# A change to a kernel

A Trainium2 kernel in raw Bass for eight cores. Each change is traced through the code before it is run; then its result is given, and at the end why.

## The inputs

From the reference program:

~~~python
kernel_name = 'mk_recurrent_d1_jaxref_1024_42da5b'
def setup_inputs(seed: int = 0):
    np.random.seed(seed)
    _w = jnp.asarray
    def _L0_attn_setup():
        import jax, jax.numpy as jnp
        import numpy as np
        DIM_IN, DIM_OUT, DIM_INNER = (1024, 1024, 512)
        key = jax.random.key(seed)
        k1, k2, k3, k4 = jax.random.split(key, 4)
        x = jax.random.normal(k1, (4, 2048, DIM_IN), dtype=jnp.float32)
        w_qkv = jax.random.uniform(k2, (DIM_INNER * 3, DIM_IN), dtype=jnp.float32, minval=-1.0, maxval=1.0) / np.sqrt(DIM_IN)
        w_out = jax.random.uniform(k3, (DIM_OUT, DIM_INNER), dtype=jnp.float32, minval=-1.0, maxval=1.0) / np.sqrt(DIM_INNER)
        b_out = jax.random.uniform(k4, (DIM_OUT,), dtype=jnp.float32, minval=-1.0, maxval=1.0) / np.sqrt(DIM_INNER)
        return {'x': x, 'w_qkv': w_qkv, 'w_out': w_out, 'b_out': b_out}
    _L0_attn_in = _L0_attn_setup()
    def _L0_ffn_setup():
        import jax, jax.numpy as jnp
        import numpy as np
        DIM = 1024
        HIDDEN = 3072
        SCALE = 1.0 / 127.0
        def _dequant(w_int, dtype):
            return w_int.astype(dtype) * jnp.asarray(SCALE, dtype)
        key = jax.random.key(seed)
        k_x, k_g, k_u, k_d = jax.random.split(key, 4)
        x = jax.random.normal(k_x, (4, 2048, DIM), dtype=jnp.float32)
        w_gate = jax.random.randint(k_g, (HIDDEN, DIM), -127, 128, dtype=jnp.int32)
        w_up = jax.random.randint(k_u, (HIDDEN, DIM), -127, 128, dtype=jnp.int32)
        w_down = jax.random.randint(k_d, (DIM, HIDDEN), -127, 128, dtype=jnp.int32)
        return {'x': x, 'w_gate': w_gate, 'w_up': w_up, 'w_down': w_down}
    _L0_ffn_in = _L0_ffn_setup()
    _d = {
        "L0_attn_x": _L0_attn_in["x"],
        "L0_attn_w_qkv": _L0_attn_in["w_qkv"],
        "L0_attn_w_out": _L0_attn_in["w_out"],
        "L0_attn_b_out": _L0_attn_in["b_out"],
        "L0_ffn_w_gate": _L0_ffn_in["w_gate"],
        "L0_ffn_w_up": _L0_ffn_in["w_up"],
        "L0_ffn_w_down": _L0_ffn_in["w_down"],
    }
    _x0 = _d["L0_attn_x"]
    _d["L0_attn_x"] = jax.random.normal(jax.random.fold_in(jax.random.key(seed), 1), (8, 2048, 1024), dtype=_x0.dtype)
    del _x0
    return _d
~~~

## The kernel

This version passes the check below. Parts that the changes do not touch are left out, as marked.

~~~python
import math
import contextlib
import numpy as np
import concourse.bass as bass
import concourse.mybir as mybir
import concourse.bass_utils as _bu
from concourse.bass_utils import run_bass_kernel_spmd
F32 = mybir.dt.float32
FP16 = mybir.dt.float16
I32 = mybir.dt.int32
AF = mybir.ActivationFunctionType
ALU = mybir.AluOpType
AX = mybir.AxisListType
T = 2048
D = 1024
DQ = 512
HID = 3072
NT = T // 128
KD = D // 128
KQ = DQ // 128
EPS = 1e-5
C_ATT = 1.0 / math.sqrt(DQ)
C127 = 1.0 / 127.0
C127SQ = 1.0 / (127.0 * 127.0)
NEG = -1.0e30
SA = 64.0
SP = 16.0
SG = 1.0 / 16.0
SD = 64.0
SH = 1.0 / 512.0
ENGINES = ("sy", "gp", "te", "ve", "se")
A11, A12, A22, S1, S2, S3, S4 = range(7)
LEFT = {1: A11, 2: A12, 3: S4, 4: A22, 5: S1, 6: S2, 7: S3}
B11, B12, B21, B22 = range(4)
T1, T2, T3, N4 = range(4)
RIGHT = {1: ("b", B11), 2: ("b", B21), 3: ("b", B22), 4: ("t", N4),
         5: ("t", T1), 6: ("t", T2), 7: ("t", T3)}
NTB = 4
NCELL = 6
CELL_STEPS = [("g", 1), ("g", 6), ("g", 5), ("u", 1), ("u", 6), ("u", 5), ("g", 2),
              ("g", 3), ("g", 7), ("u", 2), ("u", 3), ("u", 7), ("g", 4), ("u", 4)]
DOWN_STEPS = [1, 6, 5, 2, 7, 3, 4]
NSLOT = NCELL * len(CELL_STEPS) + NCELL * len(DOWN_STEPS)
NGRP = NSLOT // 2
RING = 11
class Queues:
    def __init__(self):
        self.ops = {e: [] for e in ENGINES}
        self.cnt = {}
        self.seen = {e: {} for e in ENGINES}
    def sem(self, name):
        self.cnt[name] = 0
    def wait(self, eng, *toks):
        for tok in toks:
            if tok is None:
                continue
            sem, val = tok
            assert 0 < val <= self.cnt[sem], (eng, tok, self.cnt[sem])
            if self.seen[eng].get(sem, 0) < val:
                self.seen[eng][sem] = val
                self.ops[eng].append(("w", sem, val))
    def op(self, eng, fn, inc=True):
        sem = {"te": "pe", "ve": "ve", "se": "se", "gp": "gp"}[eng]
        self.ops[eng].append(("c", fn, sem if inc else None, 1))
        if not inc:
            return None
        self.cnt[sem] += 1
        return (sem, self.cnt[sem])
    def dma(self, eng, out, in_, sem):
        self.ops[eng].append(("c", lambda e: e.dma_start(out=out, in_=in_), sem, 16))
        self.cnt[sem] += 16
        return (sem, self.cnt[sem])
    def tok(self, sem):
        return (sem, self.cnt[sem])
def build_program():
    nc = bass.Bass("TRN2", target_bir_lowering=False)
    x_d = nc.dram_tensor("x", [T, D], F32, kind="ExternalInput")
    wqkvT_d = nc.dram_tensor("wqkvT", [D, 3 * DQ], F32, kind="ExternalInput")
    woutT_d = nc.dram_tensor("woutT", [DQ, D], F32, kind="ExternalInput")
    brow_d = nc.dram_tensor("brow", [1, D], F32, kind="ExternalInput")
    wprep_d = nc.dram_tensor("wprep", [3 * NCELL, 128, 4, 1024], I32, kind="ExternalInput")
    ident_d = nc.dram_tensor("ident", [128, 128], F32, kind="ExternalInput")
    mask_d = nc.dram_tensor("mask", [128, 128], F32, kind="ExternalInput")
    out_d = nc.dram_tensor("out", [T, D], F32, kind="ExternalOutput")
    sscr_d = nc.dram_tensor("sscr", [T, D], F32)
    xs_d = nc.dram_tensor("xs_scr", [8, 128, 2, 7, 4, 128], FP16)
    wst_d = nc.dram_tensor("wst_scr", [128, NSLOT, 1024], FP16)
    off = [16896]
    def place(name, shape, dtype, at=None):
        nbytes = int(np.prod(shape[1:])) * mybir.dt.size(dtype)
        o = off[0] if at is None else at
        o = (o + 31) // 32 * 32
        t = nc.alloc_sbuf_tensor_at(name, list(shape), dtype, offset=o)
        off[0] = max(off[0], o + nbytes)
        assert off[0] <= 229200, (name, off[0])
        return t.ap()
    ident = place("identf", [128, 128], F32)
    maskt = place("maskt", [128, 128], F32)
    bbc_off = (off[0] + 31) // 32 * 32
    b_bc = place("b_bc", [128, D], F32)
    brow = place("brow_s", [1, D], F32, at=bbc_off)
    ones1 = place("ones1", [1, 128], F32)
    st12 = place("st12", [128, 2, 12], F32)
    mv = place("mv", [128, 2, 2], F32)
    stdv = place("stdv", [128, 2], F32)
    inv = place("inv", [128, 2], F32)
    negmi = place("negmi", [128, 2], F32)
    negmax = place("negmax", [128, 1], F32)
    negcm = place("negcm", [128, 1], F32)
    rsum = place("rsum", [128, 1], F32)
    invr = place("invr", [128, 1], F32)
    epsb = place("epsb", [128, 1], F32)
    base = (off[0] + 31) // 32 * 32
    def at(kb):
        return base + int(kb * 1024)
    xnT = (place("xnT_hi", [128, NT, KD, 128], FP16, at=at(0)),
           place("xnT_lo", [128, NT, KD, 128], FP16, at=at(32)))
    qT = (place("qT_hi", [128, KQ, T], FP16, at=at(64)), place("qT_lo", [128, KQ, T], FP16, at=at(80)))
    kT = (place("kT_hi", [128, KQ, T], FP16, at=at(96)), place("kT_lo", [128, KQ, T], FP16, at=at(112)))
    vtk = (place("v_hi", [128, NT, DQ], FP16, at=at(128)), place("v_lo", [128, NT, DQ], FP16, at=at(144)))
    sfp = place("s_fp", [128, 4, 512], F32, at=at(72))
    ssp = place("s_sp", [128, 2, 4, 512], FP16, at=at(88))
    wvf = place("wvf", [128, KD, DQ], F32, at=at(96))
    wvh = place("wvh", [128, KD, DQ], FP16, at=at(112))
    wvl = place("wvl", [128, KD, DQ], FP16, at=at(120))
    R3 = 160
    xt = place("xt", [128, 2, D], F32, at=at(R3))
    xnsc = place("xnsc", [128, 2, D], F32, at=at(R3 + 8))
    pfull = place("pfull", [128, T], F32, at=at(R3))
    pT = (place("pT_hi", [128, NT, 128], FP16, at=at(R3 + 8)),
          place("pT_lo", [128, NT, 128], FP16, at=at(R3 + 12)))
    wqf = place("wqf", [128, 2, KD, 128], F32, at=at(R3 + 16))
    wqh = place("wqh", [128, 2, KD, 128], FP16, at=at(R3 + 24))
    wql = place("wql", [128, 2, KD, 128], FP16, at=at(R3 + 28))
    wo = (place("wo_hi", [128, KQ, D], FP16, at=at(R3 + 16)),
          place("wo_lo", [128, KQ, D], FP16, at=at(R3 + 24)))
    oaT = (place("oaT_hi", [128, KQ, 128], FP16, at=at(R3 + 33)),
           place("oaT_lo", [128, KQ, 128], FP16, at=at(R3 + 34)))
    oaf = place("oaf", [128, DQ], F32, at=at(R3 + 35))
    stl = place("stl", [128, D], F32, at=at(R3 + 37))
    wof = [place("wof_st", [128, D], F32, at=at(R3 + 37)),
           place("wof_st2", [128, D], F32, at=at(R3 + 33))]
    sbf = place("sbf", [128, KD, 128], F32, at=at(R3 + 33))
    pb = [place(f"pb{i}", [128, 4, 1024], FP16, at=at(28 + 8 * i)) for i in range(2)]
    tbuf = [place(f"tb{i}", [128, 4, 1024], FP16, at=at(44 + 8 * i)) for i in range(2)]
    xs = place("xs", [128, 2, 2, 7, 4, 128], FP16, at=at(0))
    ring_at = [28 + 4 * i for i in range(9)] + [64, 68]
    ring = [place(f"ring{i}", [128, 2, 1024], FP16, at=at(ring_at[i])) for i in range(RING)]
    fh = place("fh", [128, 7, 512], F32, at=at(72))
    g_s1 = place("g_s1", [128, 512], F32, at=at(86))
    g_s15 = place("g_s15", [128, 512], F32, at=at(88))
    g_u2 = place("g_u2", [128, 512], F32, at=at(90))
    g_c11 = place("g_c11", [128, 512], F32, at=at(92))
    u_s1 = place("u_s1", [128, 512], F32, at=at(94))
    hA = (place("hA_hi", [128, 7, 12, 256], FP16, at=at(96)),
          place("hA_lo", [128, 7, 12, 256], FP16, at=at(138)))
    u_s15 = place("u_s15", [128, 512], F32, at=at(180))
    u_u2 = place("u_u2", [128, 512], F32, at=at(182))
    d_s1 = [place(f"d_s1{i}", [128, 512], F32, at=at(184 + 2 * i)) for i in range(2)]
    d_g = [place(f"d_g{i}", [128, 512], F32, at=at(188 + 2 * i)) for i in range(2)]
    sx = [place(f"sx{i}", [128, 2, 512], F32, at=at(192 + 4 * i)) for i in range(2)]
    d_u2 = [fh[:, 3], fh[:, 4]]
    d_s15 = [fh[:, 5], fh[:, 6]]
    ps = nc.alloc_psum_tensor("ps", [128, 4096], F32).ap()
    psA = ps[:, 0:2048]
    psB = ps[:, 2048:3072]
    psC = ps[:, 3072:4096]
    def bank(b):
        return ps[:, b * 512:(b + 1) * 512]
    k = Queues()
    sems = (["pe", "ve", "se", "gp", "dC", "dX0", "dX1", "dWq0", "dWq1", "dWv", "dWo", "dS",
             "dP0", "dP1", "dQ0", "dQ1", "dZ0", "dZ1", "dXS", "dL0", "dL1"]
            + [f"dO{i}" for i in range(8)]
            + [f"rg{i}" for i in range(RING)])
    for s in sems:
        k.sem(s)
    def copy(eng, out, in_, scale=None):
        if eng == "se":
            if scale is None:
                return k.op("se", lambda e: e.activation(out, in_, AF.Copy))
            return k.op("se", lambda e: e.activation(out, in_, AF.Copy, scale=scale))
        return k.op("ve", lambda e: e.tensor_copy(out, in_))
    def tt(out, a, b, op):
        return k.op("ve", lambda e: e.tensor_tensor(out, a, b, op))
    def stt(out, a, sc, b, op0, op1):
        return k.op("ve", lambda e: e.scalar_tensor_tensor(out, a, sc, b, op0, op1))
    def mm(out, lhsT, rhs, start, stop, inc=False, shared=False):
        return k.op("te", lambda e: e.matmul(out, lhsT, rhs, start=start, stop=stop,
                                             skip_group_check=shared), inc=inc)
    def mm_group(out, terms):
        n = len(terms)
        tok = None
        for j, (lhsT, rhs) in enumerate(terms):
            tok = mm(out, lhsT, rhs, j == 0, j == n - 1, inc=(j == n - 1))
        return tok
    def three(a, b):
        return [(a[0], b[0]), (a[0], b[1]), (a[1], b[0])]
    k.dma("sy", ident, ident_d.ap(), "dC")
    k.dma("sy", maskt, mask_d.ap(), "dC")
    t_const = k.dma("sy", brow, brow_d.ap(), "dC")
    k.op("ve", lambda e: e.memset(ones1, 1.0))
    t_ones = k.op("ve", lambda e: e.memset(epsb, EPS))
    k.wait("te", t_const, t_ones)
    for n in range(2):
        t_b = mm(psB[:, n * 512:(n + 1) * 512], ones1, brow[:, n * 512:(n + 1) * 512], True, True, inc=(n == 1))
    k.wait("ve", t_b)
    ve_bbc = copy("ve", b_bc, psB)
    x_r = x_d.ap().rearrange("(i p) d -> i p d", p=128)
    wq_r = wqkvT_d.ap().rearrange("(c p) e -> p c e", p=128)
    order = []
    for z in range(8):
# ... lines 212 to 225 left out
    def wq_load(mi):
        if mi >= 2:
            k.wait("sy", wsplit[mi - 2])
        wq_tok[mi] = k.dma("sy", wqf[:, mi % 2], wq_r[:, :, mi * 128:(mi + 1) * 128], f"dWq{mi % 2}")
    def w_split(mi):
        k.wait("ve", wq_tok[mi])
        if mi >= 2:
            k.wait("ve", wuse[mi - 2])
        t = k.op("ve", lambda e: e.tensor_scalar_mul(wqh[:, mi % 2], wqf[:, mi % 2], SA))
        k.wait("ve", t)
        wsplit[mi] = stt(wql[:, mi % 2], wqf[:, mi % 2], SA, wqh[:, mi % 2], ALU.mult, ALU.subtract)
    def wv_split(lo, hi):
        k.wait("ve", t_wv)
        t = k.op("ve", lambda e: e.tensor_scalar_mul(wvh[:, lo:hi], wvf[:, lo:hi], SA))
        k.wait("ve", t)
        return stt(wvl[:, lo:hi], wvf[:, lo:hi], SA, wvh[:, lo:hi], ALU.mult, ALU.subtract)
    def next_bank():
        b = qk_rr[0] % 4
        qk_rr[0] += 1
        k.wait("te", *qk_free.get(b, ()))
        return b
    def evac_split(b, src, dst_hi, dst_lo, before=()):
        k.wait("se", k.tok("pe"), *before)
        t = copy("se", dst_hi, src)
        k.wait("ve", t, *before)
        qk_free[b] = (tt(dst_lo, src, dst_hi, ALU.subtract),)
    def v_group(hh, tc, ready):
        k.wait("te", ready, t_wvs)
        b = next_bank()
        cols = slice(hh * 256, (hh + 1) * 256)
        terms = []
        for kc in range(KD):
            terms += three([xnT[0][:, tc, kc], xnT[1][:, tc, kc]], [wvh[:, kc, cols], wvl[:, kc, cols]])
        src = bank(b)[:, 0:256]
        mm_group(src, terms)
        evac_split(b, src, vtk[0][:, tc, cols], vtk[1][:, tc, cols])
    def qk_group(mi, n, ready, before=()):
        k.wait("te", ready, wsplit[mi])
        b = next_bank()
        terms = []
        for kc in range(KD):
            terms += three([wqh[:, mi % 2, kc], wql[:, mi % 2, kc]],
                           [xnT[0][:, 4 * n:4 * n + 4, kc], xnT[1][:, 4 * n:4 * n + 4, kc]])
        mm_group(bank(b), terms)
        dst = qT if mi < 4 else kT
        cols = slice(n * 512, (n + 1) * 512)
        evac_split(b, bank(b), dst[0][:, mi % 4, cols], dst[1][:, mi % 4, cols], before)
    wq_load(0)
    wq_load(1)
    def ln_chain(i):
# ... lines 276 to 288 left out
        t = k.op("ve", lambda e: e.tensor_scalar(negmi[:, p:p + 1], mv[:, p, 0:1], inv[:, p:p + 1], -1.0,
                                                 ALU.mult, ALU.mult))
# ... lines 291 to 295 left out
        if i + 2 < NT:
            k.wait("sy", se_ln[i])
            x_tok[i + 2] = k.dma("sy", xt[:, p], x_r[order[i + 2]], f"dX{p}")
    spill_tok = [None]
    def xn_evac_even(i):
        j = order[i]
        for half in range(2):
            cs = slice(4 * half, 4 * half + 4)
            src = psC[:, half * 512:(half + 1) * 512].rearrange("p (c n) -> p c n", c=4)
            k.wait("se", pe_tr_half[i][half])
            t = copy("se", xnT[0][:, j, cs], src)
            k.wait("ve", t)
            xn_evac[i] = tt(xnT[1][:, j, cs], src, xnT[0][:, j, cs], ALU.subtract)
    def xn_evac_odd(i):
# ... lines 310 to 320 left out
        lo, hi = psC[:, 0:512], psC[:, 512:1024]
# ... lines 322 to 327 left out
        t2 = tt(sfp[:, 1], sfp[:, 0], lo, ALU.subtract)
        k.wait("ve", t2)
        t4 = tt(sfp[:, 3], hi, sfp[:, 1], ALU.subtract)
        ps_free[i - 1] = t4
# ... lines 332 to 336 left out
        for hl in range(2):
            k.wait("gp", xn_evac[i - 1])
            k.dma("gp", xs_d.ap()[z, :, hl, 0:2], xnT[hl][:, z].rearrange("p (a c) n -> p a c n", a=2), f"dZ{z % 2}")
            k.wait("gp", xn_evac[i])
            k.dma("gp", xs_d.ap()[z, :, hl, 2], xnT[hl][:, j, 4:8], f"dZ{z % 2}")
            k.wait("gp", t_lo)
            spill_tok[0] = k.dma("gp", xs_d.ap()[z, :, hl, 3:7],
                                 ssp[:, hl].rearrange("p s (c n) -> p s c n", c=4), f"dZ{z % 2}")
# ... lines 345 to 350 left out
    for i in range(NT):
        k.wait("te", se_ln[i])
        pst = psC if i % 2 == 0 else psB
        if i == 1:
            k.wait("te", ve_bbc)
        if i >= 2:
            k.wait("te", ps_free[i - 2], xn_evac[i - 2])
        halves = []
        for half in range(2):
# ... lines 360 to 391 left out
    for mi in range(2, 8):
# ... lines 393 to 397 left out
        if mi + 2 < 8:
            wq_load(mi + 2)
    p1_done = (k.tok("ve"), k.tok("se"))
    pe_qkv = k.tok("pe")
    k.wait("gp", k.tok("dZ0"), k.tok("dZ1"), pe_qkv)
    for pr in range(2):
        xs_tok = k.dma("gp", xs[:, pr], xs_d.ap()[pr], "dXS")
    NUNIT = 3 * NCELL
    st_tok = [None] * NUNIT
    ld_tok = [None] * NUNIT
    def prep_load(u):
        if u >= 2:
            k.wait("gp", st_tok[u - 2])
        ld_tok[u] = k.dma("gp", pb[u % 2], wprep_d.ap()[u], f"dP{u % 2}")
    def prep_slot(u, pr):
        kind, c = u // NCELL, u % NCELL
        if kind == 2:
            return NCELL * len(CELL_STEPS) + NCELL * DOWN_STEPS.index(pr) + c
        return len(CELL_STEPS) * c + CELL_STEPS.index(("gu"[kind], pr))
    def prep_unit(u):
        b, t_ = pb[u % 2], tbuf[u % 2]
        k.wait("ve", ld_tok[u])
        if u >= 2:
            k.wait("ve", st_tok[u - 2])
        a1 = tt(t_[:, T1], b[:, B12], b[:, B11], ALU.subtract)
        tt(t_[:, T3], b[:, B22], b[:, B12], ALU.subtract)
        k.wait("ve", a1)
        a2 = tt(t_[:, T2], b[:, B22], t_[:, T1], ALU.subtract)
        k.wait("ve", a2)
        a4 = tt(t_[:, N4], b[:, B21], t_[:, T2], ALU.subtract)
        k.wait("sy", ld_tok[u], a4)
        for pr in range(1, 8):
            where, j = RIGHT[pr]
            src = (b if where == "b" else t_)[:, j]
            st_tok[u] = k.dma("sy", wst_d.ap()[:, prep_slot(u, pr)], src, f"dQ{u % 2}")
        if u + 2 < NUNIT:
            prep_load(u + 2)
    prep_load(0)
    prep_load(1)
    se_exp = [None] * NT
    ptr_done = [None] * NT
    pe_sc = [None] * NT
    tr_free = [p1_done, p1_done, None]
    stl_done = None
    stl_b4 = None
    tile_order = []
    for z in range(NT // 2):
        tile_order += [z, NT - 1 - z]
    pos = {g: z for z, g in enumerate(tile_order)}
    def nxt(i):
        return tile_order[pos[i] + 1] if pos[i] + 1 < NT else None
    def prv(i):
        return tile_order[pos[i] - 1] if pos[i] else None
    def scores(i):
        ncols = (i + 1) * 128
        if prv(i) is None:
            k.wait("te", *p1_done)
        else:
            k.wait("te", se_exp[prv(i)])
        qi = slice(i * 128, (i + 1) * 128)
        for b in range((ncols + 511) // 512):
            nb = min(512, ncols - b * 512)
            kj = slice(b * 512, b * 512 + nb)
            terms = []
            for kc in range(KQ):
                terms += three([qT[0][:, kc, qi], qT[1][:, kc, qi]], [kT[0][:, kc, kj], kT[1][:, kc, kj]])
            pe_sc[i] = mm_group(psA[:, b * 512:b * 512 + nb], terms)
    def softprep(j):
        ncols = (j + 1) * 128
        dg = psA[:, j * 128:(j + 1) * 128]
        k.wait("ve", pe_sc[j])
        t = tt(dg, dg, maskt, ALU.add)
        k.wait("ve", t)
        if prv(j) is not None:
            k.wait("ve", se_exp[prv(j)])
        t = k.op("ve", lambda e: e.reduce_max(negmax, psA[:, 0:ncols], axis=AX.X, negate=True))
        k.wait("ve", t)
        t = k.op("ve", lambda e: e.tensor_scalar_mul(negcm, negmax, C_ATT / (SA * SA)))
        k.wait("se", t)
        if prv(j) is not None:
            k.wait("se", ptr_done[prv(j)], invr_tok[0])
        se_exp[j] = k.op("se", lambda e: e.activation(pfull[:, 0:ncols], psA[:, 0:ncols], AF.Exp, bias=negcm,
                                                      scale=C_ATT / (SA * SA), accum_out=rsum))
    invr_tok = [None]
    scores(tile_order[0])
    softprep(tile_order[0])
    wo_r = woutT_d.ap().rearrange("(c p) o -> p c o", p=128)
    wo_lo = [None] * KQ
    for hw in range(KQ):
        if hw >= 2:
            k.wait("se", wo_lo[hw - 2])
        t = k.dma("se", wof[hw % 2], wo_r[:, hw], "dWo")
        k.wait("se", t, wsplit[7], wuse[7])
        t2 = copy("se", wo[0][:, hw], wof[hw % 2], scale=SD)
        k.wait("ve", t, t2)
        wo_lo[hw] = stt(wo[1][:, hw], wof[hw % 2], SD, wo[0][:, hw], ALU.mult, ALU.subtract)
    s_tok = None
    unit = 0
    extra = {1, 3, 5, 7}
    ring_tok = [None] * (NTB * NGRP)
    ring_use = [None] * (NTB * NGRP)
    def ring_load(n):
        if n >= NTB * NGRP:
            return
        gi = n % NGRP
        if n >= RING:
            k.wait("sy", ring_use[n - RING])
        elif n >= 9:
            k.wait("sy", k.tok("pe"))
        if n < RING:
            k.wait("sy", st_tok[NUNIT - 1], st_tok[NUNIT - 2])
        ring_tok[n] = k.dma("sy", ring[n % RING], wst_d.ap()[:, 2 * gi:2 * gi + 2], f"rg{n % RING}")
    for i in tile_order:
        k.wait("ve", se_exp[i], stl_done)
        t = k.op("ve", lambda e: e.reciprocal(invr, rsum))
        k.wait("ve", t)
        invr_tok[0] = k.op("ve", lambda e: e.tensor_scalar_mul(invr, invr, 1.0 / (SA * SP * SG * SD)))
        if nxt(i) is not None:
            scores(nxt(i))
        k.wait("te", se_exp[i])
        pT_ready = []
        slots = [psC[:, 0:512], psC[:, 512:1024], psB[:, 512:1024]]
        for g in range((i + 4) // 4):
            sl = g % 3
            if tr_free[sl] is not None:
                k.wait("te", *tr_free[sl])
            if sl == 2:
                k.wait("te", stl_done)
            jmax = min(4, i + 1 - g * 4)
            for j4 in range(jmax):
                j = g * 4 + j4
                o = slots[sl][:, j4 * 128:(j4 + 1) * 128]
                i_ = pfull[:, j * 128:(j + 1) * 128]
                t = k.op("te", lambda e, o=o, i_=i_: e.transpose(o, i_, ident), inc=(j4 == jmax - 1))
            src = slots[sl].rearrange("p (c n) -> p c n", c=4)[:, 0:jmax]
            gs = slice(g * 4, g * 4 + jmax)
            k.wait("se", t)
            t2 = copy("se", pT[0][:, gs], src, scale=SP)
            k.wait("ve", t2)
            done = stt(pT[1][:, gs], src, SP, pT[0][:, gs], ALU.mult, ALU.subtract)
            tr_free[sl] = (done,)
            pT_ready.append(done)
        ptr_done[i] = t
        k.wait("te", stl_b4)
        nmm = (i + 1) * 3
        m = 0
        for j in range(i + 1):
            if j % 4 == 0:
                k.wait("te", pT_ready[j // 4])
            for (pa, va) in three([pT[0][:, j], pT[1][:, j]], [vtk[0][:, j], vtk[1][:, j]]):
                t = mm(psB[:, 0:512], pa, va, m == 0, m == nmm - 1, inc=(m == nmm - 1))
                m += 1
        k.wait("se", t)
        t = copy("se", oaf, psB[:, 0:512])
        k.wait("te", t)
        oa_evac = []
        for mq in range(KQ):
            sl = mq % 3
            if tr_free[sl] is not None:
                k.wait("te", *tr_free[sl])
            o = slots[sl][:, 0:128]
            i_ = oaf[:, mq * 128:(mq + 1) * 128]
            t = k.op("te", lambda e, o=o, i_=i_: e.transpose(o, i_, ident))
            k.wait("se", t)
            t2 = copy("se", oaT[0][:, mq], o, scale=SG)
            k.wait("ve", t2)
            done = stt(oaT[1][:, mq], o, SG, oaT[0][:, mq], ALU.mult, ALU.subtract)
            tr_free[sl] = (done,)
            oa_evac.append(done)
        if nxt(i) is not None:
            softprep(nxt(i))
        k.wait("te", wo_lo[KQ - 1])
        for n2 in range(2):
            cols = slice(n2 * 512, (n2 + 1) * 512)
            for kc in range(KQ):
                k.wait("te", oa_evac[kc] if n2 == 0 else oa_evac[2])
                for q, (oa, wa) in enumerate(three([oaT[0][:, kc], oaT[1][:, kc]],
                                                   [wo[0][:, kc, cols], wo[1][:, kc, cols]])):
                    t = mm(psB[:, cols], oa, wa, kc == 0 and q == 0, kc == KQ - 1 and q == 2,
                           inc=(kc == KQ - 1 and q == 2))
        k.wait("ve", t, s_tok)
        stl_b4 = stt(stl[:, 0:512], psB[:, 0:512], invr, b_bc[:, 0:512], ALU.mult, ALU.add)
        stl_done = stt(stl[:, 512:1024], psB[:, 512:1024], invr, b_bc[:, 512:1024], ALU.mult, ALU.add)
        k.wait("sy", stl_done)
        s_tok = k.dma("sy", sscr_d.ap()[i * 128:(i + 1) * 128], stl, "dS")
        z = pos[i]
        for _ in range(2 if z in extra else 1):
            if unit < NUNIT:
                prep_unit(unit)
                unit += 1
        if z == NT - 2:
            assert unit == NUNIT
            for n in range(9):
                ring_load(n)
    ring_load(9)
    ring_load(10)
    free = {0: k.tok("se"), 1: k.tok("se"), 2: k.tok("se"), 3: k.tok("se"), 4: stl_done, 5: stl_done,
            6: tr_free[0][0], 7: tr_free[1][0]}
    se_att = k.tok("se")
    ve_att = k.tok("ve")
    pe_att = k.tok("pe")
    k.wait("se", pe_att, ve_att)
    k.wait("ve", pe_att, se_att)
    GB = {"g": (0, 1, 2), "u": (3, 4, 5)}
    DB = {1: (6, 7), 2: (6, 7), 6: (1, 4), 7: (1, 4), 4: (1, 4), 5: (2, 5), 3: (2, 5)}
    slot_no = [0]
    d_busy = {}
    h_ready = {}
    pe_down = None
    se_u2g = None
    def product(tb, kind, pr):
        b = GB[kind][{1: 0, 2: 0, 6: 1, 7: 1, 4: 1, 5: 2, 3: 2}[pr]]
        n, s = divmod(slot_no[0], 2)
        slot_no[0] += 1
        k.wait("te", ring_tok[n], xs_tok, free[b])
        c = LEFT[pr]
        for hp in range(2):
            o = bank(b)[:, hp * 256:(hp + 1) * 256]
            for kc in range(4):
                w = ring[n % RING][:, s, hp * 512 + kc * 128: hp * 512 + (kc + 1) * 128]
                for hl in range(2):
                    fin = hp == 1 and kc == 3 and hl == 1
                    t = mm(o, w, xs[:, :, hl, c, kc], pr in (1, 6, 5) and hp == 0 and kc == 0 and hl == 0,
                           fin, inc=fin, shared=True)
        if s == 1:
            ring_use[n] = t
            ring_load(n + RING)
        return t
    def tail_ops(c, tk):
        t_s1 = [None]
        def s12():
            k.wait("ve", tk["h21"], *d_busy.get("f34", ()))
            t = tt(fh[:, S1], u_s1, fh[:, A22], ALU.add)
            k.wait("ve", t, tk["h11"])
            t_s1[0] = tt(fh[:, S2], fh[:, S1], fh[:, A11], ALU.subtract)
        def s34():
            k.wait("ve", *d_busy.get("f56", ()))
            tk["s3"] = tt(fh[:, S3], fh[:, A11], u_s1, ALU.subtract)
            k.wait("ve", t_s1[0], tk["h12"])
            tk["s4"] = tt(fh[:, S4], fh[:, A12], fh[:, S2], ALU.subtract)
        def dst(hl, lo, hi):
            return hA[hl][:, lo:hi, 2 * c:2 * c + 2].rearrange("p s a n -> p s (a n)")
        def hi_a():
            k.wait("se", pe_down, tk["h22"], tk["h11"], tk["h12"])
            tk["ha"] = copy("se", dst(0, 0, 3), fh[:, 0:3])
        def hi_s():
            k.wait("se", tk["s4"])
            tk["hs"] = copy("se", dst(0, 3, 7), fh[:, 3:7])
        def lo_a():
            k.wait("ve", tk["ha"])
            tk["la"] = h_ready[(c, "a")] = tt(dst(1, 0, 3), fh[:, 0:3], dst(0, 0, 3), ALU.subtract)
        def lo_s():
            k.wait("ve", tk["hs"])
            h_ready[(c, "s")] = tt(dst(1, 3, 7), fh[:, 3:7], dst(0, 3, 7), ALU.subtract)
        return {0: [s12], 1: [s34, hi_a], 2: [lo_a, hi_s], 3: [lo_s]}
    def silu(out, in_, scale):
        return k.op("se", lambda e: e.activation(out, in_, AF.Silu, scale=scale))
    def cell(tb, c, tail, prev):
        tk = {}
        for idx, (kind, pr) in enumerate(CELL_STEPS):
# ... lines 658 to 688 left out
            else:
# ... lines 690 to 695 left out
                elif pr == 5:
                    k.wait("ve", t, tk["s1u"])
                    free[5] = tk["s15u"] = tt(u_s15, g, u_s1, ALU.add)
                elif pr == 2:
                    k.wait("ve", t, tk["sg11"], prev.get("ha"), prev.get("la"))
                    free[3] = tk["h11"] = stt(fh[:, A11], a, SH, g_c11, ALU.mult, ALU.mult)
                elif pr == 3:
                    k.wait("ve", t, tk["u2u"])
                    free[5] = x = tt(fh[:, A12], g, u_u2, ALU.add)
                    k.wait("ve", x, tk["sg12"])
                    tk["h12"] = stt(fh[:, A12], fh[:, A12], SH, g_u2, ALU.mult, ALU.mult)
                elif pr == 7:
                    k.wait("ve", t, tk["s15u"])
                    free[4] = x = tt(fh[:, A22], b, u_s15, ALU.add)
                    k.wait("ve", x, tk["sg22"])
                    tk["h22"] = stt(fh[:, A22], fh[:, A22], SH, g_s15, ALU.mult, ALU.mult)
                else:
                    k.wait("ve", t)
                    free[4] = x = tt(u_s1, b, u_s1, ALU.add)
                    k.wait("ve", x, tk["sg21"])
                    tk["h21"] = stt(u_s1, u_s1, SH, g_c11, ALU.mult, ALU.mult)
            for fn in tail.get(idx, ()):
                fn()
        return tk
    x_q = x_d.ap().rearrange("(i p) (b n) -> i b p n", p=128, b=2)
    s_q = sscr_d.ap().rearrange("(i p) (b n) -> i b p n", p=128, b=2)
    o_q = out_d.ap().rearrange("(i p) (b n) -> i b p n", p=128, b=2)
    blk_no = [0]
    sx_tok = {}
    sx_use = {}
    o_tok = {}
    all_blk = []
    for tb in range(NTB):
        for (ha, hb) in ((0, 0), (1, 1), (0, 1), (1, 0)):
            for j in range(2):
                all_blk.append((2 * tb + j + 8 * ha, hb))
    def sx_load(n):
        if n >= len(all_blk):
            return
        ti, hb = all_blk[n]
        if n >= 2:
            k.wait("gp", sx_use[n - 2])
        k.wait("gp", s_all)
        k.dma("gp", sx[n % 2][:, 0], s_q[ti, hb], f"dL{n % 2}")
        sx_tok[n] = k.dma("gp", sx[n % 2][:, 1], x_q[ti, hb], f"dL{n % 2}")
    s_all = k.tok("dS")
    sx_load(0)
    sx_load(1)
    def finish_block(buf, t_g):
        n = blk_no[0]
        blk_no[0] += 1
        ti, hb = all_blk[n]
        k.wait("ve", t_g, sx_tok[n])
        t = tt(buf, buf, sx[n % 2][:, 0], ALU.mult)
        k.wait("ve", t)
        sx_use[n] = t = tt(buf, buf, sx[n % 2][:, 1], ALU.add)
        k.wait("gp", t)
        o_tok[n] = k.dma("gp", o_q[ti, hb], buf, f"dO{n % 8}")
        sx_load(n + 2)
        return o_tok[n]
    SC = C127SQ / SH
    def down(tb, tail):
        nonlocal pe_down
        tk = {}
        for idx, pr in enumerate(DOWN_STEPS):
            banks = DB[pr]
            fresh = pr in (1, 6, 5)
            c = LEFT[pr]
            for u in range(NCELL):
                n, s = divmod(slot_no[0], 2)
                slot_no[0] += 1
                k.wait("te", ring_tok[n], free[banks[0]], free[banks[1]],
                       h_ready[(u, "a" if c < 3 else "s")])
                for hp in range(2):
                    w = ring[n % RING][:, s, hp * 512:(hp + 1) * 512]
                    for j in range(2):
                        for hl in range(2):
                            first = fresh and u == 0 and hp == 0 and hl == 0
                            fin = u == NCELL - 1 and hp == 1 and hl == 1
                            last = j == 1 and hl == 1 and hp == 1
                            t = mm(bank(banks[j]), hA[hl][:, c, 2 * u + hp, j * 128:(j + 1) * 128], w,
                                   first, fin, inc=last, shared=True)
                if s == 1:
                    ring_use[n] = t
                    ring_load(n + RING)
                if idx == 0 and u in tail:
                    for fn in tail[u]:
# ... lines 783 to 812 left out
    for tb in range(NTB):
# ... lines 814 to 819 left out
        if tb + 1 < NTB:
            k.wait("gp", pe_cells)
            for pr in range(2):
                t_xs = k.dma("gp", xs[:, pr], xs_d.ap()[2 * (tb + 1) + pr], "dXS")
# ... lines 824 to 826 left out
    for s in sems:
        if s.startswith("d") or s.startswith("rg"):
            k.wait("sy", k.tok(s))
    with contextlib.ExitStack() as stack:
        sem_objs = {s: stack.enter_context(nc.semaphore(s)) for s in k.cnt}
        block = stack.enter_context(nc.Block())
        def body(eng_name):
            def run(eng):
                for item in k.ops[eng_name]:
                    if item[0] == "w":
                        eng.wait_ge(sem_objs[item[1]], item[2])
                    else:
                        _, fn, inc, amt = item
                        ins = fn(eng)
                        if inc is not None:
                            ins.then_inc(sem_objs[inc], amt)
            return run
        block.sync(body("sy"))
        block.gpsimd(body("gp"))
        block.tensor(body("te"))
# ... lines 847 to 849 left out
_PROG_CACHE = {}
def _lay_gu(w):
    a = w.T.reshape(2, 4, 128, 2, NCELL, 2, 128)
    a = a.transpose(4, 2, 0, 3, 5, 1, 6)
    return a.reshape(NCELL, 128, 4, 1024)
def _lay_d(w):
    a = w.T.reshape(2, NCELL, 2, 128, 2, 512)
    a = a.transpose(1, 3, 0, 4, 2, 5)
    return a.reshape(NCELL, 128, 4, 1024)
# ... lines 859 to 868 left out
    ident = np.eye(128, dtype=np.float32)
# ... lines 870 to 884 left out
~~~

## The check

Each version is built for the chip and then run in the instruction-level simulator with its race detector on. The run must end, and the outputs must be finite and agree with the reference within bounds. A version can fail by a data race, a semaphore race, a deadlock, NaN or inf, wrong values, a read of memory that it has not written, or a refusal by the build. The simulator fills memory that was never written with NaN and refuses most reads of bytes that still belong to an earlier tile.

## Change 1, to the kernel above

~~~diff
--- before.py
+++ after.py
@@ -107,8 +107,8 @@
     negmi = place("negmi", [128, 2], F32)
     negmax = place("negmax", [128, 1], F32)
     negcm = place("negcm", [128, 1], F32)
-    rsum = place("rsum", [128, 1], F32)
-    invr = place("invr", [128, 1], F32)
+    rsum = [place(f"rsum{i}", [128, 1], F32) for i in range(2)]
+    invr = [place(f"invr{i}", [128, 1], F32) for i in range(2)]
     epsb = place("epsb", [128, 1], F32)
     base = (off[0] + 31) // 32 * 32
     def at(kb):
@@ -134,10 +134,9 @@
     wql = place("wql", [128, 2, KD, 128], FP16, at=at(R3 + 28))
     wo = (place("wo_hi", [128, KQ, D], FP16, at=at(R3 + 16)),
           place("wo_lo", [128, KQ, D], FP16, at=at(R3 + 24)))
-    oaT = (place("oaT_hi", [128, KQ, 128], FP16, at=at(R3 + 33)),
-           place("oaT_lo", [128, KQ, 128], FP16, at=at(R3 + 34)))
-    oaf = place("oaf", [128, DQ], F32, at=at(R3 + 35))
-    stl = place("stl", [128, D], F32, at=at(R3 + 37))
+    oaT = [(place(f"oaT_hi{i}", [128, KQ, 128], FP16, at=at(R3 + 33 + 2 * i)),
+            place(f"oaT_lo{i}", [128, KQ, 128], FP16, at=at(R3 + 34 + 2 * i))) for i in range(2)]
+    stl = [place("stl0", [128, D], F32, at=at(R3 + 37)), place("stl1", [128, D], F32, at=at(60))]
     wof = [place("wof_st", [128, D], F32, at=at(R3 + 37)),
            place("wof_st2", [128, D], F32, at=at(R3 + 33))]
     sbf = place("sbf", [128, KD, 128], F32, at=at(R3 + 33))
@@ -168,7 +167,7 @@
     def bank(b):
         return ps[:, b * 512:(b + 1) * 512]
     k = Queues()
-    sems = (["pe", "ve", "se", "gp", "dC", "dX0", "dX1", "dWq0", "dWq1", "dWv", "dWo", "dS",
+    sems = (["pe", "ve", "se", "gp", "dC", "dX0", "dX1", "dWq0", "dWq1", "dWv", "dWo", "dS0", "dS1",
              "dP0", "dP1", "dQ0", "dQ1", "dZ0", "dZ1", "dXS", "dL0", "dL1"]
             + [f"dO{i}" for i in range(8)]
             + [f"rg{i}" for i in range(RING)])
@@ -435,52 +434,55 @@
     prep_load(0)
     prep_load(1)
     se_exp = [None] * NT
+    pe_sc = [None] * NT
+    ve_mask = [None] * NT
     ptr_done = [None] * NT
-    pe_sc = [None] * NT
-    tr_free = [p1_done, p1_done, None]
-    stl_done = None
-    stl_b4 = None
-    tile_order = []
-    for z in range(NT // 2):
-        tile_order += [z, NT - 1 - z]
-    pos = {g: z for z, g in enumerate(tile_order)}
-    def nxt(i):
-        return tile_order[pos[i] + 1] if pos[i] + 1 < NT else None
-    def prv(i):
-        return tile_order[pos[i] - 1] if pos[i] else None
+    inv_ok = [None] * NT
+    oa_ok = [None] * NT
+    sc_free = {b: p1_done for b in range(4)}
+    tr_free = {4: p1_done, 5: p1_done}
+    av_free = p1_done
+    out_free = p1_done
+    stl_sent = [None, None]
+    def sc_base(i):
+        return 1024 if i < 8 and i % 2 else 0
     def scores(i):
+        qi = slice(i * 128, (i + 1) * 128)
         ncols = (i + 1) * 128
-        if prv(i) is None:
-            k.wait("te", *p1_done)
-        else:
-            k.wait("te", se_exp[prv(i)])
-        qi = slice(i * 128, (i + 1) * 128)
         for b in range((ncols + 511) // 512):
             nb = min(512, ncols - b * 512)
             kj = slice(b * 512, b * 512 + nb)
+            lo = sc_base(i) + b * 512
+            k.wait("te", *sc_free[lo // 512])
             terms = []
             for kc in range(KQ):
                 terms += three([qT[0][:, kc, qi], qT[1][:, kc, qi]], [kT[0][:, kc, kj], kT[1][:, kc, kj]])
-            pe_sc[i] = mm_group(psA[:, b * 512:b * 512 + nb], terms)
-    def softprep(j):
-        ncols = (j + 1) * 128
-        dg = psA[:, j * 128:(j + 1) * 128]
-        k.wait("ve", pe_sc[j])
-        t = tt(dg, dg, maskt, ALU.add)
-        k.wait("ve", t)
-        if prv(j) is not None:
-            k.wait("ve", se_exp[prv(j)])
-        t = k.op("ve", lambda e: e.reduce_max(negmax, psA[:, 0:ncols], axis=AX.X, negate=True))
+            pe_sc[i] = mm_group(ps[:, lo:lo + nb], terms)
+    def sc_mask(i):
+        lo = sc_base(i) + i * 128
+        dg = ps[:, lo:lo + 128]
+        k.wait("ve", pe_sc[i])
+        ve_mask[i] = tt(dg, dg, maskt, ALU.add)
+    def softmax(i):
+        row = ps[:, sc_base(i):sc_base(i) + (i + 1) * 128]
+        k.wait("ve", ve_mask[i])
+        if i:
+            k.wait("ve", se_exp[i - 1])
+        t = k.op("ve", lambda e: e.reduce_max(negmax, row, axis=AX.X, negate=True))
         k.wait("ve", t)
         t = k.op("ve", lambda e: e.tensor_scalar_mul(negcm, negmax, C_ATT / (SA * SA)))
         k.wait("se", t)
-        if prv(j) is not None:
-            k.wait("se", ptr_done[prv(j)], invr_tok[0])
-        se_exp[j] = k.op("se", lambda e: e.activation(pfull[:, 0:ncols], psA[:, 0:ncols], AF.Exp, bias=negcm,
-                                                      scale=C_ATT / (SA * SA), accum_out=rsum))
-    invr_tok = [None]
-    scores(tile_order[0])
-    softprep(tile_order[0])
+        if i:
+            k.wait("se", ptr_done[i - 1])
+        if i >= 2:
+            k.wait("se", inv_ok[i - 2])
+        se_exp[i] = k.op("se", lambda e: e.activation(pfull[:, 0:(i + 1) * 128], row, AF.Exp, bias=negcm,
+                                                      scale=C_ATT / (SA * SA), accum_out=rsum[i % 2]))
+        for b in range((i + 4) // 4):
+            sc_free[sc_base(i) // 512 + b] = (se_exp[i],)
+    scores(0)
+    sc_mask(0)
+    softmax(0)
     wo_r = woutT_d.ap().rearrange("(c p) o -> p c o", p=128)
     wo_lo = [None] * KQ
     for hw in range(KQ):
@@ -491,108 +493,110 @@
         t2 = copy("se", wo[0][:, hw], wof[hw % 2], scale=SD)
         k.wait("ve", t, t2)
         wo_lo[hw] = stt(wo[1][:, hw], wof[hw % 2], SD, wo[0][:, hw], ALU.mult, ALU.subtract)
-    s_tok = None
-    unit = 0
-    extra = {1, 3, 5, 7}
     ring_tok = [None] * (NTB * NGRP)
     ring_use = [None] * (NTB * NGRP)
+    RING_A = 8
     def ring_load(n):
         if n >= NTB * NGRP:
             return
         gi = n % NGRP
         if n >= RING:
             k.wait("sy", ring_use[n - RING])
-        elif n >= 9:
-            k.wait("sy", k.tok("pe"))
+        elif n >= RING_A:
+            k.wait("sy", k.tok("pe"), *stl_sent)
         if n < RING:
             k.wait("sy", st_tok[NUNIT - 1], st_tok[NUNIT - 2])
         ring_tok[n] = k.dma("sy", ring[n % RING], wst_d.ap()[:, 2 * gi:2 * gi + 2], f"rg{n % RING}")
-    for i in tile_order:
-        k.wait("ve", se_exp[i], stl_done)
-        t = k.op("ve", lambda e: e.reciprocal(invr, rsum))
-        k.wait("ve", t)
-        invr_tok[0] = k.op("ve", lambda e: e.tensor_scalar_mul(invr, invr, 1.0 / (SA * SP * SG * SD)))
-        if nxt(i) is not None:
-            scores(nxt(i))
-        k.wait("te", se_exp[i])
-        pT_ready = []
-        slots = [psC[:, 0:512], psC[:, 512:1024], psB[:, 512:1024]]
-        for g in range((i + 4) // 4):
-            sl = g % 3
-            if tr_free[sl] is not None:
-                k.wait("te", *tr_free[sl])
-            if sl == 2:
-                k.wait("te", stl_done)
-            jmax = min(4, i + 1 - g * 4)
-            for j4 in range(jmax):
-                j = g * 4 + j4
-                o = slots[sl][:, j4 * 128:(j4 + 1) * 128]
-                i_ = pfull[:, j * 128:(j + 1) * 128]
-                t = k.op("te", lambda e, o=o, i_=i_: e.transpose(o, i_, ident), inc=(j4 == jmax - 1))
-            src = slots[sl].rearrange("p (c n) -> p c n", c=4)[:, 0:jmax]
-            gs = slice(g * 4, g * 4 + jmax)
-            k.wait("se", t)
-            t2 = copy("se", pT[0][:, gs], src, scale=SP)
-            k.wait("ve", t2)
-            done = stt(pT[1][:, gs], src, SP, pT[0][:, gs], ALU.mult, ALU.subtract)
-            tr_free[sl] = (done,)
-            pT_ready.append(done)
+    def turn(i, g, ready):
+        b = 4 + g % 2
+        k.wait("te", se_exp[i], *tr_free[b])
+        jmax = min(4, i + 1 - g * 4)
+        for j4 in range(jmax):
+            j = g * 4 + j4
+            o = bank(b)[:, j4 * 128:(j4 + 1) * 128]
+            i_ = pfull[:, j * 128:(j + 1) * 128]
+            t = k.op("te", lambda e, o=o, i_=i_: e.transpose(o, i_, ident), inc=(j4 == jmax - 1))
         ptr_done[i] = t
-        k.wait("te", stl_b4)
-        nmm = (i + 1) * 3
-        m = 0
+        src = bank(b).rearrange("p (c n) -> p c n", c=4)[:, 0:jmax]
+        gs = slice(g * 4, g * 4 + jmax)
+        k.wait("se", t)
+        t2 = copy("se", pT[0][:, gs], src, scale=SP)
+        k.wait("ve", t2)
+        done = stt(pT[1][:, gs], src, SP, pT[0][:, gs], ALU.mult, ALU.subtract)
+        tr_free[b] = (done,)
+        ready.append(done)
+    def values(i, ready):
+        nonlocal av_free
+        k.wait("te", *av_free)
         for j in range(i + 1):
             if j % 4 == 0:
-                k.wait("te", pT_ready[j // 4])
-            for (pa, va) in three([pT[0][:, j], pT[1][:, j]], [vtk[0][:, j], vtk[1][:, j]]):
-                t = mm(psB[:, 0:512], pa, va, m == 0, m == nmm - 1, inc=(m == nmm - 1))
-                m += 1
-        k.wait("se", t)
-        t = copy("se", oaf, psB[:, 0:512])
-        k.wait("te", t)
-        oa_evac = []
-        for mq in range(KQ):
-            sl = mq % 3
-            if tr_free[sl] is not None:
-                k.wait("te", *tr_free[sl])
-            o = slots[sl][:, 0:128]
-            i_ = oaf[:, mq * 128:(mq + 1) * 128]
-            t = k.op("te", lambda e, o=o, i_=i_: e.transpose(o, i_, ident))
-            k.wait("se", t)
-            t2 = copy("se", oaT[0][:, mq], o, scale=SG)
-            k.wait("ve", t2)
-            done = stt(oaT[1][:, mq], o, SG, oaT[0][:, mq], ALU.mult, ALU.subtract)
-            tr_free[sl] = (done,)
-            oa_evac.append(done)
-        if nxt(i) is not None:
-            softprep(nxt(i))
-        k.wait("te", wo_lo[KQ - 1])
-        for n2 in range(2):
-            cols = slice(n2 * 512, (n2 + 1) * 512)
-            for kc in range(KQ):
-                k.wait("te", oa_evac[kc] if n2 == 0 else oa_evac[2])
-                for q, (oa, wa) in enumerate(three([oaT[0][:, kc], oaT[1][:, kc]],
-                                                   [wo[0][:, kc, cols], wo[1][:, kc, cols]])):
-                    t = mm(psB[:, cols], oa, wa, kc == 0 and q == 0, kc == KQ - 1 and q == 2,
-                           inc=(kc == KQ - 1 and q == 2))
-        k.wait("ve", t, s_tok)
-        stl_b4 = stt(stl[:, 0:512], psB[:, 0:512], invr, b_bc[:, 0:512], ALU.mult, ALU.add)
-        stl_done = stt(stl[:, 512:1024], psB[:, 512:1024], invr, b_bc[:, 512:1024], ALU.mult, ALU.add)
-        k.wait("sy", stl_done)
-        s_tok = k.dma("sy", sscr_d.ap()[i * 128:(i + 1) * 128], stl, "dS")
-        z = pos[i]
-        for _ in range(2 if z in extra else 1):
-            if unit < NUNIT:
-                prep_unit(unit)
-                unit += 1
-        if z == NT - 2:
+                k.wait("te", ready[j // 4])
+            for m in range(KQ):
+                o = bank(6)[:, m * 128:(m + 1) * 128]
+                ds = slice(m * 128, (m + 1) * 128)
+                for q, (va, pa) in enumerate(three([vtk[0][:, j, ds], vtk[1][:, j, ds]],
+                                                   [pT[0][:, j], pT[1][:, j]])):
+                    fin = j == i and q == 2
+                    t = mm(o, va, pa, j == 0 and m == 0 and q == 0, fin, inc=fin and m == KQ - 1, shared=True)
+        hi, lo = oaT[i % 2]
+        hi, lo = (x.rearrange("p c n -> p (c n)") for x in (hi, lo))
+        k.wait("se", t, wo_lo[KQ - 1])
+        t = copy("se", hi, bank(6), scale=SG)
+        k.wait("ve", t)
+        oa_ok[i] = stt(lo, bank(6), SG, hi, ALU.mult, ALU.subtract)
+        av_free = (oa_ok[i],)
+    def project(i, n2):
+        nonlocal out_free
+        cols = slice(n2 * 512, (n2 + 1) * 512)
+        oa = oaT[i % 2]
+        k.wait("te", oa_ok[i], *out_free)
+        terms = []
+        for kc in range(KQ):
+            terms += three([oa[0][:, kc], oa[1][:, kc]], [wo[0][:, kc, cols], wo[1][:, kc, cols]])
+        t = mm_group(bank(7), terms)
+        k.wait("ve", t, inv_ok[i], stl_sent[i % 2])
+        t = stt(stl[i % 2][:, cols], bank(7), invr[i % 2], b_bc[:, cols], ALU.mult, ALU.add)
+        out_free = (t,)
+        if n2 == 1:
+            k.wait("sy", t)
+            stl_sent[i % 2] = k.dma("sy", sscr_d.ap()[i * 128:(i + 1) * 128], stl[i % 2], f"dS{i % 2}")
+    extra = {10, 11, 12, 13}
+    unit = 0
+    for i in range(NT):
+        if i + 1 < NT:
+            scores(i + 1)
+            sc_mask(i + 1)
+        ready = []
+        ngr = (i + 4) // 4
+        for g in range(min(2, ngr)):
+            turn(i, g, ready)
+        if i:
+            project(i - 1, 0)
+        for g in range(2, ngr):
+            turn(i, g, ready)
+        iv, rs = invr[i % 2], rsum[i % 2]
+        k.wait("ve", se_exp[i])
+        t = k.op("ve", lambda e, iv=iv, rs=rs: e.reciprocal(iv, rs))
+        k.wait("ve", t)
+        inv_ok[i] = k.op("ve", lambda e, iv=iv: e.tensor_scalar_mul(iv, iv, 1.0 / (SA * SP * SG * SD)))
+        if i + 1 < NT:
+            softmax(i + 1)
+        values(i, ready)
+        if i:
+            project(i - 1, 1)
+        for _ in range(0 if i == 0 or i == 15 else 2 if i in extra else 1):
+            prep_unit(unit)
+            unit += 1
+        if i == NT - 2:
             assert unit == NUNIT
-            for n in range(9):
+            for n in range(RING_A):
                 ring_load(n)
-    ring_load(9)
-    ring_load(10)
-    free = {0: k.tok("se"), 1: k.tok("se"), 2: k.tok("se"), 3: k.tok("se"), 4: stl_done, 5: stl_done,
-            6: tr_free[0][0], 7: tr_free[1][0]}
+    project(NT - 1, 0)
+    project(NT - 1, 1)
+    for n in range(RING_A, RING):
+        ring_load(n)
+    free = {0: sc_free[0][0], 1: sc_free[1][0], 2: sc_free[2][0], 3: sc_free[3][0], 4: tr_free[4][0],
+            5: tr_free[5][0], 6: av_free[0], 7: out_free[0]}
     se_att = k.tok("se")
     ve_att = k.tok("ve")
     pe_att = k.tok("pe")
@@ -735,10 +739,10 @@
         ti, hb = all_blk[n]
         if n >= 2:
             k.wait("gp", sx_use[n - 2])
-        k.wait("gp", s_all)
+        k.wait("gp", *s_all)
         k.dma("gp", sx[n % 2][:, 0], s_q[ti, hb], f"dL{n % 2}")
         sx_tok[n] = k.dma("gp", sx[n % 2][:, 1], x_q[ti, hb], f"dL{n % 2}")
-    s_all = k.tok("dS")
+    s_all = (k.tok("dS0"), k.tok("dS1"))
     sx_load(0)
     sx_load(1)
     def finish_block(buf, t_g):
~~~

### Trace

1. Hunks in order.
 - `rsum` and `invr` become pairs, 64 more bytes under `base`.
 - `oaT` becomes two pairs at R3+33..37, `oaf` goes, and `stl` becomes stl0 at R3+37 and stl1 at 60 KiB.
 - `dS` splits into `dS0`/`dS1`.
 - The attention loop runs in natural order. Scores use banks 0-3 with `sc_base`, transposes banks 4/5, values bank 6 (written transposed), projection bank 7. The `oaf` round trip is removed.
 - `RING_A = 8` replaces 9. `free` and `s_all` are rebuilt.

2. Space. Offsets: ident 16896, maskt 17408, b_bc 17920, ones1 22016, st12 22528..22624, mv 22624..22640, stdv 22656, inv 22688, negmi 22720, negmax 22752, negcm 22784, rsum 22816 and 22848, invr 22880 and 22912, epsb 22944..22948. So `base` = 22976. The furthest end is stl0 and wof_st at 201 KiB: 22976 + 205824 = 228800, under the asserted 229200. It fits.

3. Who else holds stl1's bytes, 60..64? `xnT_lo` is 2 KiB per tile from 32, so these are tiles 14 and 15; ring[8] starts at 28+32 = 60. `tbuf[1]` ends at 60. The spill DMAs (dZ0/dZ1) read those xnT tiles. Can `project(1, 0)`, the first write of stl1, overtake them? It is emitted at i=2. At i=1 `prep_unit(0)` puts `k.wait("ve", ld_tok[u])` on the vector queue, and that load was issued by gp after `k.wait("gp", k.tok("dZ0"), k.tok("dZ1"), pe_qkv)`. The chain dZ, gp, dP0, ve closes it; PE's reads of xnT are under `pe_qkv` too.

4. ring[8] over stl1: n=8 takes `k.wait("sy", k.tok("pe"), *stl_sent)`, emitted after both projections of tile 15, so stl1's last send is finished. Rings 9 and 10 (64..72, over qT) take the same wait and PE is then done with scores. Rings 0-7 cover 28..60, over pb and tbuf, and wait for the last two `st_tok`. Units: i=1..14 gives 14, plus 4 extras = 18 = NUNIT; the assertion at i=14 holds.

5. oaT over wof[1] (R3+33..37), stl0 over wof[0]. `k.wait("se", t, wo_lo[KQ - 1])` precedes the first oaT write; `wo_lo[3]` follows every wof read. stl0's first write follows a PE group that waited `oa_ok[0]`, later still. The same wait covers `wo` itself before projection, since `oa_ok` is a later count on the vector semaphore than `wo_lo[3]`.

6. Score banks. Tile 0: bank 0; tile 1: bank 2; tile 5: base 1024, 768 columns, banks 2,3, diagonal at 1664 in bank 3, the last group written. Tile 7: banks 2,3. Tile 8: base 0, 1152 columns, banks 0,1,2. Can its bank 2 write meet exp(7)? `sc_free[2]` was set to `se_exp[7]` by `softmax(7)` at i=6, and `scores(8)` at i=7 waits for it; banks 0,1 wait exp(6). Tile 9 waits exp(8) in all three, tile 15 waits exp(14). The vector reads of a row precede its exp through negcm, so they are covered. The mask waits `pe_sc`, and the Trainium skill's TensorE page has matmuls completing in program order, so the last group's token covers earlier banks. No two engines meet in a bank.

7. `softmax`. The removed waits were on `ptr_done` and `invr_tok`. exp(i) now waits `ptr_done[i-1]`, whose final value is the last turn's token, before overwriting pfull, and `inv_ok[i-2]` before overwriting rsum[i%2]. At i=2 that is `inv_ok[0]`, emitted at loop i=0, ahead of `softmax(2)` at loop i=1. negmax and negcm are protected by `se_exp[i-1]`.

8. The old reciprocal also waited `stl_done`; the new one waits only `se_exp[i]`. Is invr[i%2] still being read by tile i-2's second projection? That stt sets `out_free`; PE waits for it in `project(i-1, 0)`, and the vector engine waits for that product before its stt, which precedes reciprocal(i) in its queue. At i=2: stt(0,1), PE, stt(1,0), reciprocal. Completion is carried by semaphores, not by issue order.

9. Transposes. Banks 4/5 alternate; `turn` waits `tr_free[b]`, the vector stt following the scalar copy. pT overwrite: the scalar copy of turn(i) waits a PE token later than values(i-1), so PE has finished reading. `values` waits `ready[j // 4]`, the stt that follows the scalar copy.

10. `values`. lhsT = vtk[:, j, ds] (keys × 128 features), rhs = pT[:, j] (keys × 128 queries), so bank 6 columns m*128.. hold features × queries. That is what oaT[:, m] must hold as lhsT in projection; `p c n -> p (c n)` agrees with the column layout. Do four regions in one bank spoil each other? Start is set only for j=0, m=0, q=0. The PSUM page says this clears the bits of the whole bank over the quadrants written (all four), so the first matmul at m=1,2,3 overwrites and later ones add; columns are disjoint. Stop comes four times, at m=0..3 of j=i; the page gives stop no hardware effect, and `product` already adds after a stop in the same bank with `shared=True` (pr=1 then pr=2). Only m=3 increments, last in order.

11. Scaling is SP, SA, SG, SD against 1/(SA·SP·SG·SD), unchanged. oaT[i%2] rewritten at tile i: its readers, project(i-2,·), precede values(i) on PE, and the scalar copy waits values(i)'s token. Bank 6 is freed by `oa_ok`, bank 7 by `out_free`.

12. stl send. stl[i%2] waits its own prior `stl_sent`, so each dS semaphore has one DMA in flight. `s_all` holds both totals. sx at 192..200 overlaps oaT and stl0; dS1's last increment follows project(15,1), PE's last oaT read. The scratch reads of sscr are ordered the same way. The final wait loop takes dS0 and dS1 by their `d` prefix.

13. Deadlock: every wait names a token already emitted, as the Queues assertion demands; the emission order is a valid execution order, so no cycle arises. Deferred lambdas bind function arguments or `iv=iv`, `o=o`; `(x.rearrange(...) for x in (hi, lo))` evaluates its tuple before rebinding. `nonlocal` covers `av_free` and `out_free`.

14. `free` after the loop: banks 0-3 from exp(15), 4/5 the last stt, 6 `oa_ok[15]`, 7 the last projection. Parts of `cell` and `down` are left out; the printed lines of both use none of the removed names.

15. Weighing: nothing followed to a failure. The riskiest new access is stl1 over xnT tiles 14 and 15 and ring[8], closed by `k.wait("ve", ld_tok[u])` at the front and `*stl_sent` behind; next is the shared accumulation in bank 6, closed by the single start. The forecast is that this version passes.

Verdict before the run: it passes the check (chance of passing: 90 in 100).

### Result

The version passed the check. It also gave the right result on a Trainium2 chip.

## Why change 1 passed

A near version read memory that it had not written, or went out of bounds:

~~~text
RuntimeError: Attempt to read data for sbuf tensor rsum_55 (id: 18) accessed memory that's uninitialized
~~~

From that version to this one:

~~~diff
--- before.py
+++ after.py
@@ -108,6 +108,6 @@
     negmax = place("negmax", [128, 1], F32)
     negcm = place("negcm", [128, 1], F32)
-    rsum = place("rsum", [128, 2], F32)
-    invr = place("invr", [128, 2], F32)
+    rsum = [place(f"rsum{i}", [128, 1], F32) for i in range(2)]
+    invr = [place(f"invr{i}", [128, 1], F32) for i in range(2)]
     epsb = place("epsb", [128, 1], F32)
     base = (off[0] + 31) // 32 * 32
@@ -478,5 +478,5 @@
             k.wait("se", inv_ok[i - 2])
         se_exp[i] = k.op("se", lambda e: e.activation(pfull[:, 0:(i + 1) * 128], row, AF.Exp, bias=negcm,
-                                                      scale=C_ATT / (SA * SA), accum_out=rsum[:, i % 2:i % 2 + 1]))
+                                                      scale=C_ATT / (SA * SA), accum_out=rsum[i % 2]))
         for b in range((i + 4) // 4):
             sc_free[sc_base(i) // 512 + b] = (se_exp[i],)
@@ -556,5 +556,5 @@
         t = mm_group(bank(7), terms)
         k.wait("ve", t, inv_ok[i], stl_sent[i % 2])
-        t = stt(stl[i % 2][:, cols], bank(7), invr[:, i % 2:i % 2 + 1], b_bc[:, cols], ALU.mult, ALU.add)
+        t = stt(stl[i % 2][:, cols], bank(7), invr[i % 2], b_bc[:, cols], ALU.mult, ALU.add)
         out_free = (t,)
         if n2 == 1:
@@ -575,7 +575,7 @@
         for g in range(2, ngr):
             turn(i, g, ready)
-        iv = invr[:, i % 2:i % 2 + 1]
+        iv, rs = invr[i % 2], rsum[i % 2]
         k.wait("ve", se_exp[i])
-        t = k.op("ve", lambda e, iv=iv: e.reciprocal(iv, rsum[:, i % 2:i % 2 + 1]))
+        t = k.op("ve", lambda e, iv=iv, rs=rs: e.reciprocal(iv, rs))
         k.wait("ve", t)
         inv_ok[i] = k.op("ve", lambda e, iv=iv: e.tensor_scalar_mul(iv, iv, 1.0 / (SA * SP * SG * SD)))
~~~

The easiest place to break was the binding time of the index. `Queues.op` stores a lambda; `body` calls it only after the whole program has been queued, so a name taken from `build_program` then has its last value.

In the near version the reciprocal read `rsum[:, i % 2:i % 2 + 1]`, with only `iv=iv` bound. After `for i in range(NT)` the printed lines leave `i` at 15, so every reciprocal would read column 1. Tile 0's exp writes column 0. Column 1 is first written by exp(1), which waits for a `negcm` computed on the vector engine after reciprocal(0). The message names `rsum` as uninitialized; the reader is likely reciprocal(0).

`lambda e, iv=iv, rs=rs: e.reciprocal(iv, rs)` fixes the operand when the op is queued. The exp's `accum_out=rsum[i % 2]` is safe unbound, because that `i` is the parameter of `softmax`, one per call. The old reciprocal needed no binding: there was a single `rsum`.

The write then precedes the read by `k.wait("ve", se_exp[i])`, and `inv_ok[i - 2]` keeps the next exp on the same buffer behind its reader. The deciding rule, late binding of closures, comes from the code; the message confirms the unwritten read.

The trace in hindsight. Step 13 decided it, thinly: "Deferred lambdas bind function arguments or `iv=iv`, `o=o`". That is the right question, but it passes over `rs=rs`, the binding on which the first read of `rsum` rests, and it does not say that lambdas run after the loop. Step 7 closed the reuse of rsum, step 8 that of invr.

The sums recount: `base` 22976, end 228800 under 229200, 14 + 4 = 18 units, tile 5's diagonal at 1664.

Step 14 left parts of `cell` and `down` open; the pass settles them, and the chip gave the right result too.

To carry over. When a single buffer becomes a pair chosen by a loop index inside a queued lambda, check for each lambda whether the index is a function parameter, a default argument, or a loop variable that will be read only after the loop has ended.
